# A change to a kernel

A Trainium2 kernel in raw Bass. Each change is traced through the code before it is run; then its result is given, and at the end why.

## The inputs

From the reference program:

~~~python
kernel_name = 'mk_prb_d1_jaxref_r8_18aa20'
~~~

The reference program's inputs, by name, type and shape:

~~~text
L0_attn_x: float32 [2, 1024, 256]
L0_attn_wq_down: float32 [256, 192]
L0_attn_wq_nope: float32 [192, 2048]
L0_attn_wq_rope: float32 [192, 1024]
L0_attn_wkv_down: float32 [256, 64]
L0_attn_wv_up: float32 [64, 3072]
L0_attn_wk_nope: float32 [64, 2048]
L0_attn_wk_rope: float32 [64, 1024]
L0_attn_wo: float32 [3072, 256]
L0_ffn_gate_w: float32 [32, 256]
L0_ffn_w_gate_proj: float32 [32, 96, 256]
L0_ffn_w_up_proj: float32 [32, 96, 256]
L0_ffn_w_down_proj: float32 [32, 256, 96]
~~~

## The kernel

This version passes the check below. Parts that the changes do not touch are left out, as marked.

~~~python
import numpy as np
import concourse.bass as bass
import concourse.mybir as mybir
from contextlib import ExitStack
F32 = mybir.dt.float32
F32R = mybir.dt.float32r
BF16 = mybir.dt.bfloat16
ALU = mybir.AluOpType
ACT = mybir.ActivationFunctionType
AXX = mybir.AxisListType.X
B, T, C = 2, 1024, 256
N = B * T
# ... lines 13 to 15 left out
E, I, TOPK = 32, 96, 8
P = 128
NT = N // P
CH = 512
NCH = N // CH
TPC = CH // P
# ... lines 22 to 24 left out
MASKED = -float(2 ** 120)
IT = E * I // P
PAIRSWAP = [x ^ 1 for x in range(32)]
def ge(engine, semaphore, value):
    if not isinstance(value, int) or value > 0:
# ... lines 30 to 35 stand in the diff
        ident = keep["ident"]
        x, xn, wl, wkg, stats, mv, var, std, rinv, tmp = tensors(nc, ctx, [
            ("x", [P, NT, C], F32), ("xn", [P, NT, C], F32),
            ("wl", [P, 2, 3 * P], F32), ("wkg", [P, 2, KVR + E], F32),
            ("stats", [P, NT, 6], F32), ("mv", [P, NT, 2], F32), ("var", [P, NT], F32), ("std", [P, NT], F32),
            ("rinv", [P, NT], F32), ("rtmp", [P, NT], F32)])
        xT, = tensors(nc, ctx, [("xT", [P, 2, N], F32)])
        ps_t = [[ctx.enter_context(nc.psum_tensor(f"ps_t{h}{k}", [P, CH], F32)) for k in range(2)] for h in range(2)]
        ps_l = [ctx.enter_context(nc.psum_tensor(f"ps_l{k}", [P, CH], F32)) for k in range(3)]
# ... lines 45 to 51 stand in the diff
        hi_copied, lo_done, ahead_loaded, xT_stored = sem("hi_copied"), sem("lo_done"), sem("ahead_loaded"), sem("xT_stored")
        block = ctx.enter_context(nc.Block())
        xv = d["x"].rearrange("(n p) c -> p n c", p=P)
        @block.sync
# ... lines 56 to 61 stand in the diff
            sp.dma_start(keep["raw_b"][:, :], d["b"][0]).then_inc(ahead_loaded, 16)
            for g in range(NCH):
                sp.wait_ge(xT_ready, 2 * (g + 1))
                sp.dma_start(d["xT"][:, :, g * CH:(g + 1) * CH], xT[:, :, g * CH:(g + 1) * CH]).then_inc(xT_stored, 16)
            sp.wait_ge(xT_stored, 16 * NCH)
            sp.wait_ge(ahead_loaded, 16 * 6)
        @block.vector
        def _(dve):
            def normalise(g):
                tiles = range(g * TPC, (g + 1) * TPC)
                q = slice(g * TPC, (g + 1) * TPC)
                dve.wait_ge(x_loaded[g], 16)
                for t in tiles:
                    nc.vector.bn_stats(stats[:, t, :], x[:, t, :]).then_inc(stats_done, 1)
                dve.wait_ge(stats_done, TPC * (g + 1))
                for t in tiles:
                    nc.vector.bn_aggr(mv[:, t, :], stats[:, t, :]).then_inc(aggregated, 1)
                dve.wait_ge(aggregated, TPC * (g + 1))
                nc.vector.tensor_scalar(var[:, q], mv[:, q, 1], EPS, None, ALU.add).then_inc(norm_step, 1)
                dve.wait_ge(std_done, g + 1)
                nc.vector.reciprocal(rinv[:, q], std[:, q]).then_inc(norm_step, 1)
                dve.wait_ge(norm_step, 6 * g + 2)
                nc.vector.tensor_tensor(tmp[:, q], rinv[:, q], rinv[:, q], ALU.mult).then_inc(norm_step, 1)
                dve.wait_ge(norm_step, 6 * g + 3)
                nc.vector.tensor_tensor(tmp[:, q], tmp[:, q], var[:, q], ALU.mult).then_inc(norm_step, 1)
                dve.wait_ge(norm_step, 6 * g + 4)
                nc.vector.tensor_scalar(tmp[:, q], tmp[:, q], -0.5, 1.5, ALU.mult, ALU.add).then_inc(norm_step, 1)
                dve.wait_ge(norm_step, 6 * g + 5)
                nc.vector.tensor_tensor(rinv[:, q], rinv[:, q], tmp[:, q], ALU.mult).then_inc(norm_step, 1)
                dve.wait_ge(norm_step, 6 * g + 6)
                for t in tiles:
                    nc.vector.tensor_scalar(xn[:, t, :], x[:, t, :], mv[:, t, 0:1], rinv[:, t:t + 1],
                                            ALU.subtract, ALU.mult).then_inc(normed, 1)
            def low_parts(g):
# ... lines 96 to 116 stand in the diff
            pool.wait_ge(y_zeroed, 1)
# ... lines 118 to 125 stand in the diff
            def take_xT(g):
                act.wait_ge(transposed, 2 * TPC * (g + 1))
                for k in range(2):
                    nc.scalar.activation(xT[:, k, g * CH:(g + 1) * CH], ps_t[g % 2][k][:, :], ACT.Copy).then_inc(xT_ready, 1)
            root(0)
# ... lines 131 to 133 left out
            for g in range(NCH):
                s = slice(g * CH, (g + 1) * CH)
                if g + 1 < NCH:
                    take_xT(g + 1)
                if g == 0:
# ... lines 139 to 150 stand in the diff
                nc.scalar.activation(keep["logits"][:, g * TPC:(g + 1) * TPC, :], nat[:, :, KVR:KVR + E], ACT.Copy).then_inc(hi_copied, 1)
        @block.tensor
        def _(pe):
            pe.wait_ge(ident_loaded, 16)
            def turn(g):
                ge(pe, xT_ready, 2 * (g - 1))
                for j in range(TPC):
                    t = g * TPC + j
                    pe.wait_ge(normed, t + 1)
                    for k in range(2):
                        nc.tensor.transpose(ps_t[g % 2][k][:, j * P:(j + 1) * P], xn[:, t, k * P:(k + 1) * P], ident[:, :]).then_inc(transposed, 1)
            turn(0)
# ... lines 163 to 184 stand in the diff
    for b in range(B):
        for name in STAGE:
            if (name in ("B", "WA") and b) or (first and b == 0 and name in ("Lp", "Yp0", "Yp1")):
                continue
            got.append((b, name))
    return got
FIRST, LATER = misc_order(True), misc_order(False)
AFTER_FIRST = len(PROLOGUE) + len(FIRST)
def misc(i, b, name):
    if b is None:
        n = PROLOGUE.index(name)
        return n, n % 2
    if isinstance(i, int) and i == 0:
        n = len(PROLOGUE) + FIRST.index((b, name))
        return n, n % 2
    pos = LATER.index((b, name))
    if isinstance(i, int):
        n = AFTER_FIRST + len(LATER) * (i - 1) + pos
        return n, n % 2
    return i * len(LATER) + (AFTER_FIRST - len(LATER) + pos), (AFTER_FIRST + pos) % 2
def misc_predecessor(i, b, name):
    if b is None:
        at = PROLOGUE.index(name) - 2
        return (0, None, PROLOGUE[at]) if at >= 0 else None
    if isinstance(i, int) and i == 0:
        at = FIRST.index((b, name)) - 2
# ... lines 211 to 217 stand in the diff
RING = 3
def ring_of(k):
    r = k - 1 if k < TPC else k - 2
    steps = [s for s in range(STEPS) if s not in (0, TPC)]
    if r >= RING:
# ... lines 223 to 235 left out
assert len(PIECE_AT) == NP
SIDE = {(0, 0): ["QR0"], (0, 1): ["KR0"], (1, 0): ["QR1"], (1, 1): ["KR1"], (2, 0): ["Lp"], (2, 1): ["QL0"], (3, 0): ["QL1"],
        (4, 1): ["L0"], (5, 1): ["Yp0"], (6, 1): ["Yp1"], (7, 0): ["B"], (7, 1): ["WA"], (10, 0): ["Y0"], (10, 1): ["Y1"]}
assert [x for at in sorted(SIDE) for x in SIDE[at]] == STAGE
U = 2 * STEPS
def attend(nc, d, keep):
    ctx = ExitStack()
    with ctx:
# ... lines 244 to 257 stand in the diff
            ("ohi", [P, CH], F32R), ("olo", [P, CH], F32R)])
        nm0, nm1, nm1c = tensors(nc, ctx, [("nm0", [P, 8], F32), ("nm1", [P, 2, 8], F32), ("nm1c", [P, 8], F32)])
        yacc = keep["yacc"]
        bank = lambda name: ctx.enter_context(nc.psum_tensor(name, [P, CH], F32))
        ps_s = [bank(f"ps_s{k}") for k in range(3)]
        ps_m = [bank(f"ps_m{k}") for k in range(2)]
        ps_o = bank("ps_o")
        ps_x = [bank(f"ps_x{k}") for k in range(2)]
        sem = lambda name: ctx.enter_context(nc.semaphore(name))
        a_loaded, b_loaded = sem("a_loaded"), sem("b_loaded")
        route_step, route_exp = sem("route_step"), sem("route_exp")
        scores_ready, exp_done, pv_done = sem("scores_ready"), sem("exp_done"), sem("pv_done")
# ... lines 270 to 282 stand in the diff
            with engine.Fori(1, PAIRS) as i:
                body(i)
        def probs(k, e):
            c, j, off, _ = step_of(k)
            if j == 0:
                return first[:, c, e, off:]
# ... lines 289 to 291 left out
        def consumed(i, b, name):
            s = 0 if b is None else i * 2 + b
            t = 0 if b is None else s + 1
            if name in ("QR0", "KR0", "QR1", "KR1"):
                return rope_in, t * 8 + 2 * (2 * int(name[2]) + (name[0] == "K")) + 2
            if name in ("QL0", "QL1"):
                return latent_lo, t * 4 + 2 * int(name[2]) + 2
            if name == "WA":
                return a_split, (0 if b is None else i + 1) * 4 + 4
            if name == "B":
                return b_split, i * 2 + 2
# ... lines 303 to 306 left out
        def _(sp):
            with sp.Fori(0, PAIRS) as i:
                sp.wait_ge(a_split, i * 4 + 4)
                sp.dma_start(raw_a[:, :], d["a"][i + 1]).then_inc(a_loaded, 16)
                sp.wait_ge(b_split, i * 2 + 2)
                sp.dma_start(raw_b[:, :], d["b"][i + 1]).then_inc(b_loaded, 16)
            sp.wait_ge(a_loaded, 16 * PAIRS)
            sp.wait_ge(b_loaded, 16 * PAIRS)
        @block.tensor
        def _(pe):
            def side(i, b, name, products):
                _, x = misc(i, b, name)
                last = misc_predecessor(i, b, name)
                if last is not None:
                    pe.wait_ge(*consumed(*last))
# ... lines 322 to 336 stand in the diff
                wo = raw_b[:, 256:1280].rearrange("p (e h n) -> p e h n", e=2, h=2)
                def products(out):
                    for e in range(2):
                        for h in range(2):
                            mm = nc.tensor.matmul(out[64 * e:64 * e + 64, 0:C], vt[:, e, h, :], wo[:, e, h, :], start=h == 0, stop=h == 1)
                    return mm
                side(i, b, "B", products)
            def project(i, b, name, p, to_b):
                c = int(name[2])
                s = slice((2 * to_b + c) * CH, (2 * to_b + c + 1) * CH)
                q1h, q1l, q2, kv = (keep[n][:, s] for n in ("q1hi", "q1lo", "q2", "kv"))
                hi, lo = (lhi, llo) if name[:2] == "QL" else (rhi, rlo)
                if name[:2] == "KR":
                    passes = [(rhi[:, 256:384], kv), (rlo[:, 256:384], kv)]
                else:
                    passes = [(hi[:, 0:P], q1h), (hi[:, 0:P], q1l), (hi[:, P:2 * P], q2), (lo[:, P:2 * P], q2), (lo[:, 0:P], q1h)]
                ge(pe, a_split, p * 4 + 4)
                def products(out):
                    for n, (w, x) in enumerate(passes):
                        mm = nc.tensor.matmul(out[:, :], w, x, start=n == 0, stop=n == len(passes) - 1)
                    return mm
                side(i, b, name, products)
            def piece(s, n, b):
                e, t, k0, keys = PIECES[n]
                ge(pe, piece_max, s * NP + n - 1)
# ... lines 362 to 367 left out
                mm = nc.tensor.matmul(out[:, 0:keys], qhi[b][e][:, t * P:(t + 1) * P], khi[b][e][:, k0:k0 + keys],
                                      start=True, stop=not diagonal)
                if diagonal:
                    mm = nc.tensor.matmul(out[:, keys - P:keys], mask16[:, :], ident16[:, :], start=False, stop=True)
                mm.then_inc(piece_ready, 1)
            def scores(s, b, k, e):
# ... lines 374 to 392 left out
                nc.tensor.matmul(out[:, off:], klo[b][e][:, kk], qhi[b][e][:, q], start=False, stop=True).then_inc(scores_ready, 1)
# ... lines 394 to 402 left out
            def row_sums(i, b, name, s, c):
                for e in range(2):
                    pe.wait_ge(*sums(s, c, 7 if c else 3, e))
                def products(out):
                    for e in range(2):
                        mm = nc.tensor.matmul(out[64 * e:64 * e + 64, :], ones[:, 0:64], first[:, c, e, :], start=True, stop=True)
                    return mm
                side(i, b, name, products)
            def project_out(i, b, name, s, c, m):
                pe.wait_ge(b_split, i * 2 + 2 if name[1] != "p" or b else i * 2)
                pe.wait_ge(olo_done, s * 2 + c + 1)
                def products(out):
                    cols = slice(m * P, (m + 1) * P)
                    nc.tensor.matmul(out[:, :], bhi[:, cols], ohi[:, :], start=True, stop=False)
                    nc.tensor.matmul(out[:, :], bhi[:, cols], olo[:, :], start=False, stop=False)
                    return nc.tensor.matmul(out[:, :], blo[:, cols], ohi[:, :], start=False, stop=True)
                side(i, b, name, products)
            def body(i):
                for b in range(B):
# ... lines 422 to 424 left out
                    for k in range(STEPS):
                        def side_work(half):
                            for name in SIDE.get((k, half), ()):
                                if name in ("B", "WA"):
                                    if b == 0:
                                        fold_b(i, b) if name == "B" else fold_a(i, b, i + 1)
# ... lines 431 to 450 left out
                        if k:
                            values(s, b, k - 1)
                        elif earlier:
                            values(s - 1, 1 - b, STEPS - 1)
# ... lines 455 to 464 stand in the diff
            s = 2 * PAIRS - 1
            values(s, 1, STEPS - 1)
            n = AFTER_FIRST + len(LATER) * (PAIRS - 1)
            for e in range(2):
# ... lines 469 to 479 stand in the diff
        @block.scalar
        def _(act):
            def exponent(s, k, e):
                c, j, off, _ = step_of(k)
                u = s * U + 2 * k + e
                act.wait_ge(scores_ready, u + 1)
                if j:
                    _, before = ring_of(k)
                    ge(act, pv_done, s * U + 2 * before + e + 1)
# ... lines 489 to 494 left out
                    ge(act, *sums(sb, cb, jb, e))
                nc.scalar.activation(probs(k, e), ps_s[(2 * k + e) % 3][:, off:], ACT.Exp, scale=SCALE).then_inc(exp_done, 1)
            def first_free(i, b, c):
                if c == 0:
                    if b == 1:
                        act.wait_ge(misc_ready, misc(i, 0, "L0")[0] + 1)
                    elif not isinstance(i, int):
                        act.wait_ge(misc_ready, misc(i, 0, "QR0")[0] - 2)
                elif b == 1 or not isinstance(i, int):
                    act.wait_ge(misc_ready, misc(i, b, "Lp")[0] + 1)
            def latent_hi(i, b, c, to_b):
                n, x = misc(i, b, f"QL{c}")
                act.wait_ge(misc_ready, n + 1)
                cs = slice(c * CH, (c + 1) * CH)
                nc.scalar.activation(qhi[to_b][1][0:64, cs], ps_x[x][0:64, :], ACT.Copy).then_inc(hi_done, 1)
                nc.scalar.activation(qhi[to_b][0][64:P, cs], ps_x[x][64:P, :], ACT.Copy).then_inc(hi_done, 1)
            def rope_hi(s, c, to_b):
                cs = slice(c * CH, (c + 1) * CH)
                for g, to in ((2 * c, qhi), (2 * c + 1, khi)):
                    act.wait_ge(rope_sum, s * 4 + g + 1)
                    nc.scalar.activation(to[to_b][0][0:64, cs], t1[0:64, g, :], ACT.Copy).then_inc(hi_done, 1)
                    nc.scalar.activation(to[to_b][1][64:P, cs], t1[64:P, g, :], ACT.Copy).then_inc(hi_done, 1)
            def shift_matrix(s, c):
# ... lines 518 to 523 left out
                for e in range(2):
                    for t in range(TPC):
                        m = (nm1c if c else nm0)[:, e * TPC + t:e * TPC + t + 1]
                        nc.scalar.activation(shift[:, c, e, t * P:(t + 1) * P], ident[:, :], ACT.Copy, scale=m).then_inc(
                            shift1_done if c else shift0_done, 1)
            def copy_out(s, c):
                act.wait_ge(pv_done, s * U + (U if c else 8))
                ge(act, on_done, s * 2 + c)
                nc.scalar.activation(oe[:, :], ps_o[:, :], ACT.Copy).then_inc(o_copied, 1)
            def out_hi(s, c, last_y):
# ... lines 534 to 536 left out
                nc.scalar.activation(ohi[:, :], on[:, :], ACT.Copy).then_inc(ohi_done, 1)
            def body(i):
                for b in range(B):
                    s = i * 2 + b
                    earlier = b == 1 or not isinstance(i, int)
                    for k in range(STEPS):
# ... lines 543 to 552 left out
                        if k == 3:
                            latent_hi(i, b, 1, 1 - b)
                            rope_hi(s + 1, 0, 1 - b)
                            if earlier:
                                last = misc(i, 0, "Y1")[0] if b else misc(i, 0, "QR0")[0] - 1
# ... lines 558 to 561 left out
                            rope_hi(s + 1, 1, 1 - b)
                        if k == 7:
                            out_hi(s, 0, misc(i, b, "Yp1")[0] if earlier else None)
                        if k == 8:
                            shift_matrix(s + 1, 0)
# ... lines 567 to 574 stand in the diff
                rope_hi(0, c, 0)
            shift_matrix(0, 0)
            pairs_loop(act, body)
            s = 2 * PAIRS - 1
            copy_out(s, 1)
            out_hi(s, 1, AFTER_FIRST + len(LATER) * (PAIRS - 1) - 1)
        @block.vector
        def _(dve):
            def rope_products(i, b, name, g, s):
                n, x = misc(i, b, name)
                c = g // 2
                ge(dve, rope_lo, (s - 1) * 8 + 2 * g + 2)
                dve.wait_ge(misc_ready, n + 1)
                nc.vector.tensor_tensor(t1[:, g, :], ps_x[x][:, :], cosv[:, c * CH:(c + 1) * CH], ALU.mult).then_inc(rope_in, 1)
                nc.vector.stream_shuffle(sh[:, g, :], ps_x[x][:, :], PAIRSWAP).then_inc(rope_in, 1)
            def latent_low(i, b, c, s, to_b):
                _, x = misc(i, b, f"QL{c}")
                cs = slice(c * CH, (c + 1) * CH)
                dve.wait_ge(hi_done, s * 12 + 2 * c + 2)
                nc.vector.tensor_tensor(qlo[to_b][1][0:64, cs], ps_x[x][0:64, :], qhi[to_b][1][0:64, cs].bitcast(F32),
                                        ALU.subtract).then_inc(latent_lo, 1)
                nc.vector.tensor_tensor(qlo[to_b][0][64:P, cs], ps_x[x][64:P, :], qhi[to_b][0][64:P, cs].bitcast(F32),
                                        ALU.subtract).then_inc(latent_lo, 1)
            def split_a(i, b, p):
                n, x = misc(i, b, "WA")
                ge(dve, a_loaded, p * 16)
                nc.vector.tensor_copy(rhi[:, :], raw_a[:, 640:1024]).then_inc(a_split, 1)
                dve.wait_ge(misc_ready, n + 1)
                nc.vector.tensor_copy(lhi[:, :], ps_x[x][:, 0:256]).then_inc(a_split, 1)
                dve.wait_ge(a_split, p * 4 + 2)
                nc.vector.tensor_tensor(rlo[:, :], raw_a[:, 640:1024], rhi[:, :].bitcast(F32), ALU.subtract).then_inc(a_split, 1)
                nc.vector.tensor_tensor(llo[:, :], ps_x[x][:, 0:256], lhi[:, :].bitcast(F32), ALU.subtract).then_inc(a_split, 1)
            def split_b(i, b):
                n, x = misc(i, b, "B")
                dve.wait_ge(misc_ready, n + 1)
                nc.vector.tensor_copy(bhi[:, :], ps_x[x][:, 0:256]).then_inc(b_split, 1)
                dve.wait_ge(b_split, i * 2 + 1)
                nc.vector.tensor_tensor(blo[:, :], ps_x[x][:, 0:256], bhi[:, :].bitcast(F32), ALU.subtract).then_inc(b_split, 1)
# ... lines 613 to 616 left out
            def maximum(s, n):
# ... lines 618 to 624 left out
                to = nm0[:, col:col + 1] if t < TPC else nm1[:, int(k0 > 0), col:col + 1]
                nc.vector.tensor_reduce(out=to, in_=ps_m[n % 2][:, 0:keys], axis=AXX, op=ALU.max, negate=True).then_inc(piece_max, 1)
            def add_probs(s, k):
# ... lines 628 to 633 left out
                nc.vector.tensor_tensor(first[:, c, 0, off:], first[:, c, 0, off:], probs(k, 0), ALU.add).then_inc(sum_dve, 1)
            def normalise(n, x, s, c):
                dve.wait_ge(misc_ready, n + 1)
                ge(dve, on_done, s * 2 + c)
                nc.vector.reciprocal(rec[:, :], ps_x[x][:, :]).then_inc(rec_done, 1)
                dve.wait_ge(rec_done, s * 2 + c + 1)
                dve.wait_ge(o_copied, s * 2 + c + 1)
                ge(dve, olo_done, s * 2 + c)
                nc.vector.tensor_tensor(on[:, :], oe[:, :], rec[:, :], ALU.mult).then_inc(on_done, 1)
            def add_out(n, x, s, b, c, m):
                dve.wait_ge(misc_ready, n + 1)
                ge(dve, y_added, s * 4 + 2 * c + m - 4)
                at = slice(b * T + c * CH, b * T + (c + 1) * CH)
                nc.vector.tensor_tensor(yacc[:, m, at], yacc[:, m, at], ps_x[x][:, :], ALU.add).then_inc(y_added, 1)
# ... lines 648 to 650 left out
            def body(i):
                for b in range(B):
                    s = i * 2 + b
                    earlier = b == 1 or not isinstance(i, int)
                    for k in range(STEPS):
# ... lines 656 to 669 left out
                        for slot in range(4):
# ... lines 671 to 677 left out
                            if k == 10 and slot in (0, 2):
                                add_out(*misc(i, b, f"Y{slot // 2}"), s, b, 0, slot // 2)
                        if k % TPC or k > TPC:
                            add_probs(s, k)
                        if k == 4:
                            normalise(*misc(i, b, "L0"), s, 0)
            def route_choice():
                for t in range(NT):
                    nc.vector.max(top[:, t, :], logits[:, t, :]).then_inc(route_step, 1)
                dve.wait_ge(route_step, NT)
                nc.vector.tensor_tensor(shifted[:, :, :], logits[:, :, :], top[:, :, 0:1].broadcast_to([P, NT, E]),
                                        ALU.subtract).then_inc(route_step, 1)
                for t in range(NT):
                    nc.vector.match_replace(rest[:, t, :], top[:, t, :], logits[:, t, :], MASKED * 64).then_inc(route_step, 1)
            def route_weights():
                dve.wait_ge(route_step, 2 * NT + 1)
                nc.vector.tensor_tensor(rest[:, :, :], rest[:, :, :], logits[:, :, :], ALU.not_equal).then_inc(route_step, 1)
                dve.wait_ge(route_step, 2 * NT + 2)
                dve.wait_ge(route_exp, 1)
                nc.vector.tensor_tensor(rest[:, :, :], rest[:, :, :], shifted[:, :, :], ALU.mult).then_inc(route_step, 1)
                dve.wait_ge(route_step, 2 * NT + 3)
                nc.vector.tensor_reduce(out=total[:, :], in_=rest[:, :, :], axis=AXX, op=ALU.add).then_inc(route_step, 1)
                dve.wait_ge(route_step, 2 * NT + 4)
                nc.vector.reciprocal(total[:, :], total[:, :]).then_inc(route_step, 1)
                dve.wait_ge(route_step, 2 * NT + 5)
                for half in range(2):
# ... lines 704 to 710 stand in the diff
                latent_low(0, None, c, 0, 0)
            for n in range(NP):
                maximum(0, n)
# ... lines 714 to 722 stand in the diff
                c = g // 2
                pool.wait_ge(rope_in, s * 8 + 2 * g + 2)
                nc.gpsimd.tensor_tensor(sh[:, g, :], sh[:, g, :], sinv[:, c * CH:(c + 1) * CH], ALU.mult).then_inc(rope_sin, 1)
                pool.wait_ge(rope_sin, s * 4 + g + 1)
                nc.gpsimd.tensor_tensor(t1[:, g, :], t1[:, g, :], sh[:, g, :], ALU.add).then_inc(rope_sum, 1)
            def rope_low(s, g, to_b, before):
                c = g // 2
                cs = slice(c * CH, (c + 1) * CH)
                hi, lo = (khi, klo) if g % 2 else (qhi, qlo)
# ... lines 732 to 734 left out
                for e, rows in ((0, slice(0, 64)), (1, slice(64, P))):
                    ge(pool, rope_lo, s * 8 + 2 * g + e)
                    nc.gpsimd.tensor_tensor(lo[to_b][e][rows, cs], t1[rows, g, :], hi[to_b][e][rows, cs].bitcast(F32),
                                            ALU.subtract).then_inc(rope_lo, 1)
                pool.wait_ge(rope_lo, s * 8 + 2 * g + 2)
            def add_probs(s, k):
# ... lines 741 to 746 left out
                nc.gpsimd.tensor_tensor(first[:, c, 1, off:], first[:, c, 1, off:], probs(k, 1), ALU.add).then_inc(sum_pool, 1)
            def out_low(s, c):
                pool.wait_ge(ohi_done, s * 2 + c + 1)
                nc.gpsimd.tensor_tensor(olo[:, :], on[:, :], ohi[:, :].bitcast(F32), ALU.subtract).then_inc(olo_done, 1)
# ... lines 751 to 778 left out
ROUND = 1024
UNITS = ROUND // CH
SLOTS = 3
UP_AT, DOWN_AT, SEL_AT, TW = C, 2 * C, 3 * C, 3 * C + P
def mix(nc, d, keep, out):
    ctx = ExitStack()
    with ctx:
        yacc, w2, ident = keep["yacc"], keep["w2"], keep["ident"]
# ... lines 787 to 789 left out
        raw, whi, wlo, gs, hf, hh, hl = tensors(nc, ctx, [
            ("raw", [P, SLOTS, TW], F32), ("whi", [P, SLOTS, TW], F32R), ("wlo", [P, SLOTS, SEL_AT], F32R),
            ("gs", [P, 2, CH], F32), ("hf", [P, 2, CH], F32), ("hh", [P, 2, CH], F32R), ("hl", [P, 2, CH], F32R)])
        bank = lambda name: ctx.enter_context(nc.psum_tensor(name, [P, CH], F32))
        ps_y = [[bank(f"ps_y{m}{c}") for c in range(UNITS)] for m in range(2)]
        ps_g, ps_u, ps_w, ps_t = bank("ps_g"), bank("ps_u"), bank("ps_w"), bank("ps_tr")
        sem = lambda name: ctx.enter_context(nc.semaphore(name))
        x_loaded, res_loaded, w_loaded = sem("xT_loaded"), sem("res_loaded"), [sem(f"w_loaded{q}") for q in range(SLOTS)]
        w_transposed, w_hi, w_lo = sem("w_transposed"), sem("w_hi"), sem("w_lo")
        zeroed, x_hi, x_lo, expert_hi, expert_lo = sem("zeroed"), sem("x_hi"), sem("x_lo"), sem("expert_hi"), sem("expert_lo")
        weights_bcast, gate_ready, up_ready, silu_done, gated, h_done, h_hi, h_lo, down_done = (
            sem("weights_bcast"), sem("gate_ready"), sem("up_ready"), sem("silu_done"), sem("gated"), sem("h_done"),
            sem("h_hi"), sem("h_lo"), sem("down_done"))
        y_summed, y_transposed, y_final, stored = sem("y_summed"), sem("y_transposed"), sem("y_final"), sem("stored")
# ... lines 804 to 806 left out
        ROUNDS = N // ROUND
        TR = ROUND // P
# ... lines 809 to 815 left out
        def _(sp):
# ... lines 817 to 833 left out
            at = (ROUNDS - 1) * TR
# ... lines 835 to 842 left out
        def _(pe):
            for g in range(NCH):
                for j in range(TPC):
                    mm = nc.tensor.transpose(turned(g)[0:2 * E, j * P:(j + 1) * P], w2[:, g * TPC + j, :], ident[:, :])
# ... lines 847 to 849 left out
            def down(r, i, q, c, first):
# ... lines 851 to 853 left out
                for m in range(2):
                    cols = slice(DOWN_AT + m * P, DOWN_AT + (m + 1) * P)
                    nc.tensor.matmul(ps_y[m][c][:, :], whi[:, q, cols], hh[:, c, :], start=first, stop=False, skip_group_check=True)
                    nc.tensor.matmul(ps_y[m][c][:, :], whi[:, q, cols], hl[:, c, :], start=False, stop=False, skip_group_check=True)
                    mm = nc.tensor.matmul(ps_y[m][c][:, :], wlo[:, q, cols], hh[:, c, :], start=False, stop=True, skip_group_check=True)
                mm.then_inc(down_done, 1)
            def turn_back(r):
                for t in range(TR):
# ... lines 862 to 864 left out
                    for m in range(2):
                        mm = nc.tensor.transpose(ps_t[:, (t % 2) * C + m * P:(t % 2) * C + (m + 1) * P],
                                                 yacc[:, m, r * ROUND + t * P:r * ROUND + (t + 1) * P], ident[:, :])
                    mm.then_inc(y_transposed, 1)
            for r in range(ROUNDS):
                pe.wait_ge(x_lo, 2 * r + 2)
                def body(i):
                    for q in range(SLOTS):
                        for c in range(UNITS):
# ... lines 874 to 879 left out
                            for out_ps, w0, done in ((ps_g, 0, gate_ready), (ps_u, UP_AT, up_ready)):
                                if done is up_ready:
                                    ge(pe, h_done, n)
                                for k in range(2):
                                    cols = slice(w0 + k * P, w0 + (k + 1) * P)
                                    nc.tensor.matmul(out_ps[:, :], whi[:, q, cols], xhi[:, k, tokens], start=k == 0, stop=False)
                                    nc.tensor.matmul(out_ps[:, :], whi[:, q, cols], xlo[:, k, tokens], start=False, stop=False)
                                    mm = nc.tensor.matmul(out_ps[:, :], wlo[:, q, cols], xhi[:, k, tokens], start=False, stop=k == 1)
# ... lines 888 to 900 left out
        def _(act):
# ... lines 902 to 914 left out
            for r in range(ROUNDS):
                def body(i):
                    for q in range(SLOTS):
                        for c in range(UNITS):
# ... lines 919 to 925 left out
                            nc.scalar.activation(hh[:, c, :], hf[:, c, :], ACT.Copy).then_inc(h_hi, 1)
# ... lines 927 to 930 left out
        def _(dve):
            def split_x(r):
                for k in range(2):
                    dve.wait_ge(x_hi, 2 * r + k + 1)
                    at = slice(r * ROUND, (r + 1) * ROUND)
                    nc.vector.tensor_tensor(xlo[:, k, at], xtf[:, k, :], xhi[:, k, at].bitcast(F32), ALU.subtract).then_inc(x_lo, 1)
            def split_weights(q, n):
                dve.wait_ge(expert_hi, n + 1)
                nc.vector.tensor_tensor(wlo[:, q, :], raw[:, q, 0:SEL_AT], whi[:, q, 0:SEL_AT].bitcast(F32), ALU.subtract).then_inc(expert_lo, 1)
            def add_residual(r):
                dve.wait_ge(res_loaded, 16)
                for t in range(0, TR, 2):
                    dve.wait_ge(y_transposed, r * TR + t + 2)
                    for h in range(2):
                        n = r * TR + t + h
                        nc.vector.tensor_tensor(yout[:, n, :], xres[:, n, :], ps_t[:, h * C:(h + 1) * C], ALU.add).then_inc(y_final, 1)
            nc.vector.memset(wst[2 * E:P, :].bitcast(F32), 0.0).then_inc(zeroed, 1)
            for g in range(NCH):
                at = slice(g * CH, (g + 1) * CH)
                dve.wait_ge(w_hi, g + 1)
                nc.vector.tensor_tensor(wst[E:2 * E, at], turned(g)[E:2 * E, :], wst[E:2 * E, at].bitcast(F32), ALU.subtract).then_inc(w_lo, 1)
            split_weights(0, 0)
            split_x(0)
            for r in range(ROUNDS):
# ... lines 955 to 972 left out
                for c in range(UNITS):
                    dve.wait_ge(down_done, (r + 1) * UR - (UNITS - 1 - c))
                    for m in range(2):
                        at = slice(r * ROUND + c * CH, r * ROUND + (c + 1) * CH)
                        nc.vector.tensor_tensor(yacc[:, m, at], yacc[:, m, at], ps_y[m][c][:, :], ALU.add).then_inc(y_summed, 1)
            add_residual(ROUNDS - 1)
        @block.gpsimd
        def _(pool):
            for r in range(ROUNDS):
                def body(i):
                    for q in range(SLOTS):
                        for c in range(UNITS):
                            n = i * (SLOTS * UNITS) + (r * UR + q * UNITS + c)
                            pool.wait_ge(h_hi, n + 1)
                            ge(pool, down_done, n - 1)
                            nc.gpsimd.tensor_tensor(hl[:, c, :], hf[:, c, :], hh[:, c, :].bitcast(F32), ALU.subtract).then_inc(h_lo, 1)
                tiles_loop(pool, body)
def build(nc, d, out):
    ctx = ExitStack()
    with ctx:
        keep = {}
        for name, shape, dt in (("ident", [P, P], F32), ("w2", [P, NT, 2 * E], F32), ("yacc", [P, 2, N], F32)):
            keep[name] = ctx.enter_context(nc.sbuf_tensor(name, shape, dt))
# ... lines 996 to 1005 stand in the diff
def laid_out(inputs):
    g = {k: np.asarray(v) for k, v in inputs.items()}
    wqd, wkvd = g["L0_attn_wq_down"], g["L0_attn_wkv_down"]
    wl = np.concatenate([wqd, wqd[:, P:], wkvd, wkvd], axis=1)
    wkg = np.concatenate([wkvd, g["L0_ffn_gate_w"].T], axis=1)
# ... lines 1011 to 1016 left out
    for p in range(PAIRS):
        for e in range(2):
# ... lines 1019 to 1023 left out
            for half in range(2):
                r = slice(h * D + 96 * half, h * D + 96 * half + 96)
                b[p, :, 128 * e + 64 * half:128 * e + 64 * half + 64] = wvu[:, r].T
                b[p, :, 256 + 512 * e + 256 * half:512 + 512 * e + 256 * half] = wo[r, :]
        r = slice(p * P, (p + 1) * P)
# ... lines 1029 to 1061 left out
~~~

## The check

Each version is built for the chip and then run in the instruction-level simulator with its race detector on. The run must end, and the outputs must be finite and agree with the reference within bounds. A version can fail by a data race, a semaphore race, a deadlock, NaN or inf, wrong values, a read of memory that it has not written, or a refusal by the build. The simulator fills memory that was never written with NaN and refuses most reads of bytes that still belong to an earlier tile.

## Change 1, to the kernel above

~~~diff
--- before.py
+++ after.py
@@ -30,6 +30,14 @@
         engine.wait_ge(semaphore, value)
 def tensors(nc, ctx, specs):
     return [ctx.enter_context(nc.sbuf_tensor(name, shape, dt)) for name, shape, dt in specs]
+def fold_nope(nc, raw_a, out):
+    qn = raw_a[:, 0:512].rearrange("p (e n) -> p e n", e=2)
+    kn = raw_a[:, 512:640].rearrange("p (e n) -> p e n", e=2)
+    for part in range(2):
+        for at, e in ((0, 1), (64, 0)):
+            mm = nc.tensor.matmul(out[:, part * P + at:part * P + at + 64], qn[:, e, part * P:(part + 1) * P],
+                                  kn[:, e, :], start=True, stop=True)
+    return mm
 def prepare(nc, d, keep):
     ctx = ExitStack()
     with ctx:
@@ -45,7 +53,7 @@
         ps_n = ctx.enter_context(nc.psum_tensor("ps_n", [P, CH], F32))
         sem = lambda name: ctx.enter_context(nc.semaphore(name))
         x_loaded = [sem(f"x_loaded{g}") for g in range(NCH)]
-        y_zeroed, ident_loaded = sem("y_zeroed"), sem("ident_loaded")
+        y_zeroed, ident_loaded, consts16_done, folded = sem("y_zeroed"), sem("ident_loaded"), sem("consts16_done"), sem("folded")
         weights_loaded, stats_done, aggregated, norm_step = sem("weights_loaded"), sem("stats_done"), sem("aggregated"), sem("norm_step")
         std_done, normed, transposed, xT_ready = sem("std_done"), sem("normed"), sem("transposed"), sem("xT_ready")
         latent_ready, natural_ready = sem("latent_ready"), sem("natural_ready")
@@ -56,6 +64,10 @@
         def _(sp):
             for g in range(NCH):
                 sp.dma_start(x[:, g * TPC:(g + 1) * TPC, :], xv[:, g * TPC:(g + 1) * TPC, :]).then_inc(x_loaded[g], 16)
+                if g == 0:
+                    sp.dma_start(wl[:, :, :], d["wl"]).then_inc(weights_loaded, 16)
+                if g == 1:
+                    sp.dma_start(wkg[:, :, :], d["wkg"]).then_inc(weights_loaded, 16)
             for name, to in (("cos", keep["cosv"]), ("sin", keep["sinv"]), ("ones", keep["ones"]), ("mask", keep["raw_mask"])):
                 sp.dma_start(to[:, :], d[name]).then_inc(ahead_loaded, 16)
             sp.dma_start(keep["raw_a"][:, :], d["a"][0]).then_inc(ahead_loaded, 16)
@@ -96,21 +108,29 @@
                 s = slice(g * CH, (g + 1) * CH)
                 b, c = g // 2, g % 2
                 cs = slice(c * CH, (c + 1) * CH)
-                dve.wait_ge(hi_copied, 7 * g + 3)
-                for lo, ps, hi in (
-                        (keep["q1lo"][:, s], ps_l[0][:, :], keep["q1hi"][:, s]),
-                        (keep["q2"][64:P, s], ps_l[1][64:P, :], keep["q2"][64:P, s])):
+                for count, lo, ps, hi in (
+                        (3, keep["kv"][64:P, s], ps_l[2][64:P, :], keep["kv"][64:P, s]),
+                        (3, keep["klo"][b][0][64:P, cs], ps_l[2][64:P, :], keep["khi"][b][0][64:P, cs]),
+                        (3, keep["klo"][b][1][0:64, cs], ps_l[2][0:64, :], keep["khi"][b][1][0:64, cs]),
+                        (4, keep["q1lo"][:, s], ps_l[0][:, :], keep["q1hi"][:, s]),
+                        (5, keep["q2"][64:P, s], ps_l[1][64:P, :], keep["q2"][64:P, s])):
+                    dve.wait_ge(hi_copied, 7 * g + count)
                     nc.vector.tensor_tensor(lo, ps, hi.bitcast(F32), ALU.subtract).then_inc(lo_done, 1)
-                dve.wait_ge(hi_copied, 7 * g + 5)
-                for lo, ps, hi in (
-                        (keep["klo"][b][0][64:P, cs], ps_l[2][64:P, :], keep["khi"][b][0][64:P, cs]),
-                        (keep["klo"][b][1][0:64, cs], ps_l[2][0:64, :], keep["khi"][b][1][0:64, cs]),
-                        (keep["kv"][64:P, s], ps_l[2][64:P, :], keep["kv"][64:P, s])):
-                    nc.vector.tensor_tensor(lo, ps, hi.bitcast(F32), ALU.subtract).then_inc(lo_done, 1)
+            def split_first_weights():
+                dve.wait_ge(ahead_loaded, 16 * 6)
+                raw = keep["raw_a"][:, 640:1024]
+                nc.vector.tensor_copy(keep["rhi"][:, :], raw).then_inc(keep["a_split"], 1)
+                dve.wait_ge(folded, 1)
+                nc.vector.tensor_copy(keep["lhi"][:, :], ps_t[0][0][:, 0:256]).then_inc(keep["a_split"], 1)
+                dve.wait_ge(keep["a_split"], 2)
+                nc.vector.tensor_tensor(keep["rlo"][:, :], raw, keep["rhi"][:, :].bitcast(F32), ALU.subtract).then_inc(keep["a_split"], 1)
+                nc.vector.tensor_tensor(keep["llo"][:, :], ps_t[0][0][:, 0:256], keep["lhi"][:, :].bitcast(F32), ALU.subtract).then_inc(keep["a_split"], 1)
             for g in range(NCH):
                 normalise(g)
             for g in range(NCH):
                 low_parts(g)
+                if g == 2:
+                    split_first_weights()
         @block.gpsimd
         def _(pool):
             nc.gpsimd.memset(keep["yacc"][:, :, :], 0.0).then_inc(y_zeroed, 1)
@@ -118,8 +138,6 @@
         @block.scalar
         def _(act):
             act.dma_start(ident[:, :], d["ident"]).then_inc(ident_loaded, 16)
-            act.dma_start(wl[:, :, :], d["wl"]).then_inc(weights_loaded, 16)
-            act.dma_start(wkg[:, :, :], d["wkg"]).then_inc(weights_loaded, 16)
             def root(g):
                 act.wait_ge(norm_step, 6 * g + 1)
                 nc.scalar.activation(std[:, g * TPC:(g + 1) * TPC], var[:, g * TPC:(g + 1) * TPC], ACT.Sqrt).then_inc(std_done, 1)
@@ -139,12 +157,19 @@
                     root(3)
                 b, c = g // 2, g % 2
                 cs = slice(c * CH, (c + 1) * CH)
-                act.wait_ge(latent_ready, 3 * (g + 1))
-                nc.scalar.activation(keep["q1hi"][:, s], ps_l[0][:, :], ACT.Copy).then_inc(hi_copied, 1)
-                nc.scalar.activation(keep["q2"][:, s], ps_l[1][:, :], ACT.Copy).then_inc(hi_copied, 1)
+                act.wait_ge(latent_ready, 3 * g + 1)
                 nc.scalar.activation(keep["kv"][:, s], ps_l[2][:, :], ACT.Copy).then_inc(hi_copied, 1)
                 nc.scalar.activation(keep["khi"][b][0][64:P, cs], ps_l[2][64:P, :], ACT.Copy).then_inc(hi_copied, 1)
                 nc.scalar.activation(keep["khi"][b][1][0:64, cs], ps_l[2][0:64, :], ACT.Copy).then_inc(hi_copied, 1)
+                act.wait_ge(latent_ready, 3 * g + 2)
+                nc.scalar.activation(keep["q1hi"][:, s], ps_l[0][:, :], ACT.Copy).then_inc(hi_copied, 1)
+                act.wait_ge(latent_ready, 3 * g + 3)
+                nc.scalar.activation(keep["q2"][:, s], ps_l[1][:, :], ACT.Copy).then_inc(hi_copied, 1)
+                if g == 1:
+                    act.wait_ge(ident_loaded, 16)
+                    act.wait_ge(ahead_loaded, 16 * 6)
+                    for to, of in (("ident16", "ident"), ("ones16", "ones"), ("mask16", "raw_mask")):
+                        nc.scalar.activation(keep[to][:, :], keep[of][:, :], ACT.Copy).then_inc(consts16_done, 1)
                 act.wait_ge(natural_ready, g + 1)
                 nat = ps_n[:, 0:TPC * (KVR + E)].rearrange("p (t n) -> p t n", t=TPC)
                 nc.scalar.activation(keep["kvn"][:, g * TPC:(g + 1) * TPC, :], nat[:, :, 0:KVR], ACT.Copy).then_inc(hi_copied, 1)
@@ -163,22 +188,28 @@
             pe.wait_ge(weights_loaded, 32)
             for g in range(NCH):
                 s = slice(g * CH, (g + 1) * CH)
-                if g + 1 < NCH:
+                if g + 1 < NCH - 1:
                     turn(g + 1)
                 pe.wait_ge(xT_ready, 2 * (g + 1))
-                ge(pe, lo_done, 5 * g)
-                ge(pe, hi_copied, 7 * g)
-                for m in range(3):
+                for m, lows in ((2, 3), (0, 4), (1, 5)):
+                    ge(pe, lo_done, 5 * (g - 1) + lows if g else 0)
+                    ge(pe, hi_copied, 7 * (g - 1) + lows if g else 0)
                     for k in range(2):
                         mm = nc.tensor.matmul(ps_l[m][:, :], wl[:, k, m * P:(m + 1) * P], xT[:, k, s], start=k == 0, stop=k == 1)
                     mm.then_inc(latent_ready, 1)
+                ge(pe, hi_copied, 7 * g)
                 for j in range(TPC):
                     for k in range(2):
                         mm = nc.tensor.matmul(ps_n[:, j * (KVR + E):(j + 1) * (KVR + E)], xT[:, k, (g * TPC + j) * P:(g * TPC + j + 1) * P],
                                               wkg[:, k, :], start=k == 0, stop=k == 1)
                 mm.then_inc(natural_ready, 1)
+                if g == 1:
+                    turn(3)
+                    pe.wait_ge(xT_ready, 6)
+                    pe.wait_ge(ahead_loaded, 16 * 6)
+                    fold_nope(nc, keep["raw_a"], ps_t[0][0]).then_inc(folded, 1)
 STEPS = 12
-PROLOGUE = ["WA", "QR0", "KR0", "QR1", "KR1", "QL0", "QL1"]
+PROLOGUE = ["QR0", "KR0", "QR1", "KR1", "QL0", "QL1"]
 STAGE = ["QR0", "KR0", "QR1", "KR1", "Lp", "QL0", "QL1", "L0", "Yp0", "Yp1", "B", "WA", "Y0", "Y1"]
 def misc_order(first):
     got = []
@@ -211,7 +242,7 @@
         return (0, *FIRST[at]) if at >= 0 else (0, None, PROLOGUE[at])
     at = LATER.index((b, name)) - 2
     return (i, *LATER[at]) if at >= 0 else (i - 1, *LATER[at])
-assert len(LATER) % 2 == 0 and (AFTER_FIRST - len(LATER)) % 2 == 0
+assert len(LATER) % 2 == 0
 def step_of(k):
     c, j = (0, k) if k < TPC else (1, k - TPC)
     return c, j, max(0, j * P - c * CH), j * P >= c * CH
@@ -244,14 +275,12 @@
         khi, klo, kvn = keep["khi"], keep["klo"], keep["kvn"]
         qhi, qlo = ([[ctx.enter_context(nc.sbuf_tensor(f"q{w}{b}{e}", [P, T], F32R)) for e in range(2)] for b in range(B)]
                     for w in ("hi", "lo"))
-        cosv, sinv, ident, ones, raw_mask, raw_a, raw_b = (keep[n] for n in ("cosv", "sinv", "ident", "ones", "raw_mask", "raw_a", "raw_b"))
-        ident16, ones16, mask16, rest, shifted, top, total = tensors(nc, ctx, [
-            ("ident16", [P, P], BF16), ("ones16", [P, P], BF16), ("mask16", [P, P], BF16),
+        cosv, sinv, ident, ones, raw_a, raw_b = (keep[n] for n in ("cosv", "sinv", "ident", "ones", "raw_a", "raw_b"))
+        ident16, ones16, mask16, rhi, rlo, lhi, llo = (keep[n] for n in ("ident16", "ones16", "mask16", "rhi", "rlo", "lhi", "llo"))
+        rest, shifted, top, total = tensors(nc, ctx, [
             ("rest", [P, NT, E], F32), ("shifted", [P, NT, E], F32), ("top", [P, NT, 8], F32), ("total", [P, NT], F32)])
         logits, w2 = keep["logits"], keep["w2"]
-        rhi, rlo, lhi, llo, bhi, blo = tensors(nc, ctx, [
-            ("rhi", [P, 384], F32R), ("rlo", [P, 384], F32R), ("lhi", [P, 256], F32R), ("llo", [P, 256], F32R),
-            ("bhi", [P, 256], F32R), ("blo", [P, 256], F32R)])
+        bhi, blo = tensors(nc, ctx, [("bhi", [P, 256], F32R), ("blo", [P, 256], F32R)])
         t1, sh, first, ring, shift, oe, rec, on, ohi, olo = tensors(nc, ctx, [
             ("t1", [P, 4, CH], F32), ("sh", [P, 4, CH], F32), ("first", [P, 2, 2, CH], F32), ("ring", [P, RING, 2, CH], F32),
             ("shift", [P, 2, 2, CH], BF16), ("oe", [P, CH], F32), ("rec", [P, CH], F32), ("on", [P, CH], F32),
@@ -270,13 +299,12 @@
         misc_ready = sem("misc_ready")
         piece_ready, piece_max, halves_joined = sem("piece_ready"), sem("piece_max"), sem("halves_joined")
         shift0_done, shift1_done = sem("shift0_done"), sem("shift1_done")
-        a_split, b_split = sem("a_split"), sem("b_split")
+        a_split, b_split = keep["a_split"], sem("b_split")
         rope_in, rope_sin, rope_sum = sem("rope_in"), sem("rope_sin"), sem("rope_sum")
         hi_done, latent_lo, rope_lo = sem("hi_done"), sem("latent_lo"), sem("rope_lo")
         sum_pool, sum_dve = sem("sum_pool"), sem("sum_dve")
         o_copied, rec_done, on_done, ohi_done, olo_done, y_added = (sem("o_copied"), sem("rec_done"), sem("on_done"),
                                                                     sem("ohi_done"), sem("olo_done"), sem("y_added"))
-        consts16_done = sem("consts16_done")
         block = ctx.enter_context(nc.Block())
         def pairs_loop(engine, body):
             body(0)
@@ -322,15 +350,7 @@
                 products(ps_x[x]).then_inc(misc_ready, 1)
             def fold_a(i, b, p):
                 ge(pe, a_loaded, p * 16)
-                qn = raw_a[:, 0:512].rearrange("p (e n) -> p e n", e=2)
-                kn = raw_a[:, 512:640].rearrange("p (e n) -> p e n", e=2)
-                def products(out):
-                    for part in range(2):
-                        for at, e in ((0, 1), (64, 0)):
-                            mm = nc.tensor.matmul(out[:, part * P + at:part * P + at + 64], qn[:, e, part * P:(part + 1) * P],
-                                                  kn[:, e, :], start=True, stop=True)
-                    return mm
-                side(i, b, "WA", products)
+                side(i, b, "WA", lambda out: fold_nope(nc, raw_a, out))
             def fold_b(i, b):
                 ge(pe, b_loaded, i * 16)
                 vt = raw_b[:, 0:256].rearrange("p (e h n) -> p e h n", e=2, h=2)
@@ -455,10 +475,8 @@
                         maxima(2)
                         side_work(1)
                         maxima(3)
-            fold_a(0, None, 0)
-            for name in PROLOGUE[1:]:
+            for name in PROLOGUE:
                 project(0, None, name, 0, 0)
-            pe.wait_ge(consts16_done, 3)
             for n in range(NP):
                 piece(0, n, 0)
             pairs_loop(pe, body)
@@ -469,11 +487,11 @@
                 pe.wait_ge(*sums(s, 1, 7, e))
             pe.wait_ge(y_added, s * 4 + 2)
             for e in range(2):
-                mm = nc.tensor.matmul(ps_x[0][64 * e:64 * e + 64, :], ones[:, 0:64], first[:, 1, e, :], start=True, stop=True)
+                mm = nc.tensor.matmul(ps_x[n % 2][64 * e:64 * e + 64, :], ones[:, 0:64], first[:, 1, e, :], start=True, stop=True)
             mm.then_inc(misc_ready, 1)
             pe.wait_ge(olo_done, 2 * s + 2)
             for m in range(2):
-                out, cols = ps_x[1 - m], slice(m * P, (m + 1) * P)
+                out, cols = ps_x[(n + 1 + m) % 2], slice(m * P, (m + 1) * P)
                 nc.tensor.matmul(out[:, :], bhi[:, cols], ohi[:, :], start=True, stop=False)
                 nc.tensor.matmul(out[:, :], bhi[:, cols], olo[:, :], start=False, stop=False)
                 nc.tensor.matmul(out[:, :], blo[:, cols], ohi[:, :], start=False, stop=True).then_inc(misc_ready, 1)
@@ -567,8 +585,6 @@
                         if k == 6 and b == 0 and not earlier:
                             act.wait_ge(route_step, NT + 1)
                             nc.scalar.activation(shifted[:, :, :], shifted[:, :, :], ACT.Exp).then_inc(route_exp, 1)
-            for to, of in ((ident16, ident[:, :]), (ones16, ones[:, :]), (mask16, raw_mask[:, :])):
-                nc.scalar.activation(to[:, :], of, ACT.Copy).then_inc(consts16_done, 1)
             for c in range(2):
                 latent_hi(0, None, c, 0)
             for c in range(2):
@@ -704,7 +720,6 @@
                     nc.vector.tensor_tensor(w2[:, :, half * E:(half + 1) * E], rest[:, :, :],
                                             total[:, :].rearrange("p (n o) -> p n o", o=1).broadcast_to([P, NT, E]),
                                             ALU.mult).then_inc(route_step, 1)
-            split_a(0, None, 0)
             for c in range(2):
                 rope(0, None, c, 0)
             for c in range(2):
@@ -714,9 +729,9 @@
             pairs_loop(dve, body)
             s = 2 * PAIRS - 1
             n = AFTER_FIRST + len(LATER) * (PAIRS - 1)
-            normalise(n, 0, s, 1)
+            normalise(n, n % 2, s, 1)
             for m in range(2):
-                add_out(n + 1 + m, 1 - m, s, 1, 1, m)
+                add_out(n + 1 + m, (n + 1 + m) % 2, s, 1, 1, m)
         @block.gpsimd
         def _(pool):
             def rope_sum_of(s, g):
@@ -996,10 +1011,13 @@
         with ExitStack() as inner:
             for name, shape, dt in (("q1hi", [P, N], F32R), ("q1lo", [P, N], F32R), ("q2", [P, N], F32R), ("kv", [P, N], F32R),
                                     ("kvn", [P, NT, KVR], F32), ("logits", [P, NT, E], F32), ("cosv", [P, T], F32), ("sinv", [P, T], F32),
-                                    ("ones", [P, P], F32), ("raw_mask", [P, P], F32), ("raw_a", [P, 1024], F32), ("raw_b", [96, 1280], F32)):
+                                    ("ones", [P, P], F32), ("raw_mask", [P, P], F32), ("raw_a", [P, 1024], F32), ("raw_b", [96, 1280], F32),
+                                    ("ident16", [P, P], BF16), ("ones16", [P, P], BF16), ("mask16", [P, P], BF16),
+                                    ("rhi", [P, 384], F32R), ("rlo", [P, 384], F32R), ("lhi", [P, 256], F32R), ("llo", [P, 256], F32R)):
                 keep[name] = inner.enter_context(nc.sbuf_tensor(name, shape, dt))
             for w in ("khi", "klo"):
                 keep[w] = [[inner.enter_context(nc.sbuf_tensor(f"{w}{b}{e}", [P, T], F32R)) for e in range(2)] for b in range(B)]
+            keep["a_split"] = inner.enter_context(nc.semaphore("a_split"))
             prepare(nc, d, keep)
             attend(nc, d, keep)
         mix(nc, d, keep, out)
~~~

### Trace

1. The hunks, in order:
 - `fold_nope` is new at module level: four matmuls into `out` columns 0..255.
 - `prepare` gains semaphores `consts16_done` and `folded`.
 - The `wl` and `wkg` DMAs move from ACT to SP, still on `weights_loaded`.
 - `low_parts` is reordered to kv, klo0, klo1, q1lo, q2, with counts 3,3,3,4,5.
 - `split_first_weights` is new on DVE (rhi, lhi, rlo, llo, `a_split`).
 - The ACT copies are reordered, and bf16 constants are made at g=1.
 - The PE latent order becomes 2,0,1, `turn(3)` moves to the end of g=1, and the fold goes into `ps_t[0][0]`.
 - `PROLOGUE` loses "WA" and an assert is weakened.
 - `attend` takes seven tensors and `a_split` from `keep`, and loses `fold_a(0, None, 0)`, `split_a(0, None, 0)`, the constants and their wait.
 - The tail banks become `n % 2`.
 - `build` allocates the moved names.

2. SP loads. Does `weights_loaded` still mean both tensors? PE waits for 32 and exactly two DMAs add 16 each, so only full completion of both reaches 32. `ahead_loaded` has six DMAs (cos, sin, ones, mask, raw_a, raw_b), and every new wait is for 96, again the full total. The Trainium skill's DMA page warns about partial counts on a shared semaphore; no wait here uses one.

3. ACT order against the counts. For g, `hi_copied` runs kv 7g+1, khi0 7g+2, khi1 7g+3, q1hi 7g+4, q2 7g+5, kvn 7g+6, logits 7g+7. ACT waits `latent_ready` 3g+1, 3g+2, 3g+3; PE increments after m=2, then 0, then 1. So kv/khi read `ps_l[2]` after its group, q1hi reads `ps_l[0]`, q2 reads `ps_l[1]`. The three constant copies use `consts16_done`, so the numbering holds.

4. `low_parts`. Does kv in place spoil a later read? It writes `keep["kv"][64:P, s]` first; klo reads khi and `ps_l[2]`, not kv, and ACT's khi copies read PSUM. Could DVE and ACT hit one bank at once? Count 3 means ACT has finished all three reads of bank 2; counts 4 and 5 do the same for banks 0 and 1.

5. PE reuse of `ps_l`. For g=1: m=2 waits `lo_done` 3 and `hi_copied` 3; m=0 waits 4 and 4; m=1 waits 5 and 5. These match bank 2 (three lows), bank 0 (fourth), bank 1 (fifth). For g=3 they are 13/17, 14/18, 15/19. `ps_n` waits `hi_copied` 7g, the previous logits copy. All are closed.

6. `turn`. Trips: turn(0) early, turn(1) at g=0, turn(2) at g=1 (2 < 3), turn(3) at the end of g=1, none at g=2. turn(3) waits `xT_ready` 4, so `ps_t[1]` has been read by take_xT(1). `transposed` reaches 32, which is what take_xT(3) wants.

7. Fold into `ps_t[0][0]`. Its last reader is take_xT(2), giving `xT_ready` 5 and 6; PE waits for 6. No later turn uses `ps_t[0]`. The outputs are four 64-column blocks covering 0..255 on all 128 partitions. Each is a single `start=True, stop=True` matmul, so clearing the bank's bits harms no open group. `folded` sits on the last matmul, and matmuls complete in program order. DVE reads after `folded` 1.

8. Deadlock question. ACT at g=1 needs `transposed` 24 (turn(2), issued at PE's g=1 start), latent 4..6, `ahead_loaded` and `natural_ready` 2, which PE posts before turn(3). PE's wait for 6 needs ACT's take_xT(2), first in ACT's trip g=1. turn(3) needs `normed` 16; DVE finishes all normalises before lows, and root(3) is issued in ACT's g=0. DVE's low_parts(2) needs `hi_copied` up to 19, hence take_xT(3), which follows turn(3). It then waits `folded`, posted before PE's g=2. PE's g=3 needs `lo_done` up to 15, posted before the split. No cycle appears.

9. `split_first_weights`. rhi gives `a_split` 1, lhi 2, then a wait for 2 before rlo and llo read them, finishing at 4. raw_a is loaded, by the 96 wait. rlo's two SBUF inputs both start at partition 0, so the quadrant hazard does not arise.

10. Removed waits in `attend`. PE's `consts16_done` wait and WA's production are replaced by the boundary between the two blocks. Is that an order? kvn and logits (the last `hi_copied` increments, 27 and 28) are awaited by no printed line inside prepare. `route_choice` reads logits in attend with no wait of its own either. What closes a block is not printed, so this order rests on the block boundary, and the constants, written during g=1, need nothing stronger. ACT's ident read has `ident_loaded`; ones and mask have `ahead_loaded`.

11. `a_split` across blocks starts attend at 4. `project` with p=0 waits 4. SP trip i=0 waits 4 and overwrites raw_a at once; its readers (fold, rhi, rlo) belong to the earlier block. The next `split_a` has p=1: it waits for 6, and 4+2=6. Trip i=1 on SP waits 8. The counter keeps its old meaning and lives in `inner`, outside both contexts.

12. `misc` numbers. PROLOGUE is 6, FIRST is 28-2-3=23, LATER 26, so AFTER_FIRST is 29. Symbolic: n = 26i+3+pos, parity (29+pos)%2; 26i is even and 3 and 29 are both odd, so they agree. Hence the dropped half of the assert is unnecessary. For FIRST[0], n=6, predecessor PROLOGUE[-2]=QL0, n=4, same bank, wait `latent_lo` 2. FIRST[1] has predecessor QL1, wait 4. At i=1, pos 0: n=29, predecessor (0, 1, "Y0"), n=27, both odd. QR0 and KR0 of the prologue have no predecessor.

13. Tail. n = 29+26(PAIRS-1) is odd, so sums go to `ps_x[1]`, whose former user was Y0 at n-2; `y_added` s*4+2 covers Y0 and Y1. m=0 writes bank 0 (Y1's, consumed). m=1 writes bank 1, which normalise read before `olo_done` 2s+2. DVE's `normalise(n, n % 2...)` and `add_out(..., (n + 1 + m) % 2...)` name the same banks. The ACT waits shown are relative to `misc`, so they shift along with it. Left-out lines with absolute numbers, if any, cannot be judged.

14. Names and space. `raw_mask` leaves the unpacking; no printed attend line still reads it. `prepare` grows by 768+5120 bytes per partition, against large tensors of about 150 KiB; growth is small. PSUM stays at 4+3+1=8 banks.

15. Weighing: no fault is found. The riskiest new access is the fold's write to `ps_t[0][0]`, closed by `pe.wait_ge(xT_ready, 6)`; next is the odd parity of the banks, closed by the `n % 2` tail. The forecast is a pass, with the remaining doubt in unprinted lines and the block boundary.

Verdict before the run: it passes the check (chance of passing: 88 in 100).

### Result

The version passed the check.

## Why change 1 passed

A near version failed with a data race:

~~~text
PsumBankConflict: PSUM bank conflict (core 0): DVE READ(ps_l2) and the earlier Activation READ(ps_l2) both use PSUM bank 6, partitions 64-95, and nothing orders them: the earlier instruction is Activation instruction #11 and engine DVE is only synchronized with Activation instructions through #10.
Prior Instruction I-254 : ACT Activation out=[dt.float32r@khi00_set+65536:[[1024, 64], [1, 512]]] in=[dt.float32@ps_l2_set+32768:[[512, 64], [1, 512]], 0, 1, 0] func=ActivationFunctionType.Copy  update:S[hi_copied]++1
[cut]
~~~

From that version to this one:

~~~diff
--- before.py
+++ after.py
@@ -110,6 +110,6 @@
                 cs = slice(c * CH, (c + 1) * CH)
                 for count, lo, ps, hi in (
-                        (1, keep["kv"][64:P, s], ps_l[2][64:P, :], keep["kv"][64:P, s]),
-                        (2, keep["klo"][b][0][64:P, cs], ps_l[2][64:P, :], keep["khi"][b][0][64:P, cs]),
+                        (3, keep["kv"][64:P, s], ps_l[2][64:P, :], keep["kv"][64:P, s]),
+                        (3, keep["klo"][b][0][64:P, cs], ps_l[2][64:P, :], keep["khi"][b][0][64:P, cs]),
                         (3, keep["klo"][b][1][0:64, cs], ps_l[2][0:64, :], keep["khi"][b][1][0:64, cs]),
                         (4, keep["q1lo"][:, s], ps_l[0][:, :], keep["q1hi"][:, s]),
~~~

The weak spot is bank sharing inside `low_parts`. ACT reads `ps_l[2]` three times per g (kv, khi0, khi1, reaching `hi_copied` 7g+3) and DVE subtracts from the same bank. The line that keeps it right is `(3, keep["kv"][64:P, s], ps_l[2][64:P, :], keep["kv"][64:P, s])`: DVE's first read waits until all three ACT reads have completed.

The near version had 1 there. DVE could then start after the kv copy alone, while ACT's khi0 copy was reading partitions 64 to 127 of that bank. The message names that pair: Activation #11 writes `khi00_set`, and DVE is ordered only through #10. The offset (column 0 of khi00) puts it at g=0. The printed part of the message does not show the DVE instruction, but being ordered only through #10, the kv copy, fits the kv subtraction with count 1; a wait for count 2 would have covered #11.

The second changed count mattered less. At count 2 only the khi1 copy could be outstanding; it reads partitions 0 to 63 while DVE reads 64 to 127, which are different quadrants.

The deciding rule, that two engines may not use one bank and quadrant at once even for two reads, comes from the message and from the skill's PSUM page. That page reports an error status and mostly wrong data for colliding reads; this pair was not run on a chip. Banks 0 and 1 of `ps_l` have one ACT reader each, so counts 4 and 5 suffice.

The trace in hindsight. Step 4 decided it: "Count 3 means ACT has finished all three reads of bank 2" is exactly what the near version lacked. Step 15 ranked the fold's write as riskiest, though that access was equally closed by `pe.wait_ge(xT_ready, 6)`. The recounts hold: 13/17, 14/18, 15/19 at g=3; 6, 23, 26 and 29 for the misc order; 768+5120 bytes. Step 10 rested on the block boundary, whose closing behaviour is not printed, and step 13 on left-out lines having no absolute misc numbers. The simulator pass settles both for the checker, not for a chip.

To carry over. When a change splits one semaphore wait into per-operand counts, check for each count which other-engine reads of the same PSUM bank and quadrant may still be outstanding, not only whether the operand's own producer is done.
